# A change to a kernel

A Trainium2 kernel in raw Bass for eight cores. Each change is traced through the code before it is run; then its result is given, and at the end why.

## The inputs

From the reference program:

~~~python
kernel_name = 'mk_conv_preact_d1_conv_nchw192_9b1ea6'
_drawn_inputs = setup_inputs
def setup_inputs(seed: int = 0):
    np.random.seed(seed)
    _w = jnp.asarray
    def _rec_inputs():
        import jax
        import jax.numpy as jnp
        _gk = jax.random.key(seed)
        x = -0.0002221 + 1 * jax.random.normal(jax.random.fold_in(_gk, 1), (2, 192, 256, 256), jnp.float32)
        return x
    x = _rec_inputs()
    def _L0_conv_setup():
        import jax, jax.numpy as jnp
        import numpy as np
        DIM = 192
        HEADS = 8
        EPS = 1e-12
        def _l2norm(t):
            n = jnp.sqrt(jnp.sum(t * t, axis=-1, keepdims=True))
            return t / jnp.maximum(n, EPS)
        key = jax.random.key(seed)
        k1, k2, k3, k4 = jax.random.split(key, 4)
        b, c, h, w = (2, DIM, 256, 256)
        x = jax.random.normal(k1, (b, c, h, w), dtype=jnp.float32)
        qkv_w = jax.random.normal(k2, (3 * c, c), dtype=jnp.float32) * (1.0 / np.sqrt(c))
        dw_w = jax.random.normal(k3, (3 * c, 1, 3, 3), dtype=jnp.float32) * (1.0 / 3.0)
        proj_w = jax.random.normal(k4, (c, c), dtype=jnp.float32) * (1.0 / np.sqrt(c))
        temperature = jnp.ones((HEADS, 1, 1), dtype=jnp.float32)
        return {'x': x, 'qkv_w': qkv_w, 'dw_w': dw_w, 'proj_w': proj_w, 'temperature': temperature}
    _L0_conv_all = _L0_conv_setup()
    _L0_conv_in = {k: v for k, v in _L0_conv_all.items() if k in ('qkv_w', 'dw_w', 'proj_w', 'temperature', )}
    del _L0_conv_all
    return {
        "x": x,
        "L0_conv_qkv_w": _L0_conv_in["qkv_w"],
        "L0_conv_dw_w": _L0_conv_in["dw_w"],
        "L0_conv_proj_w": _L0_conv_in["proj_w"],
        "L0_conv_temperature": _L0_conv_in["temperature"],
    }
def setup_inputs(seed=0):
    import zlib
    import numpy as np
    out = dict(_drawn_inputs(seed))
    spreads = {'L0_conv_temperature': (1.0, 0.2)}
    factors = {}
    for name, (base, spread) in spreads.items():
        noise = np.random.default_rng([zlib.crc32(name.encode()), seed]).standard_normal(out[name].shape)
        drawn = base * np.exp(spread * noise) if base else spread * noise
        out[name] = jnp.asarray(drawn.astype(out[name].dtype))
    for name, factor in factors.items():
        out[name] = (out[name] * factor).astype(out[name].dtype)
    return out
~~~

## The kernel

This version passes the check below. Parts that the changes do not touch are left out, as marked.

~~~python
from contextlib import ExitStack
import numpy as np
from concourse import mybir
ALU = mybir.AluOpType
ACT = mybir.ActivationFunctionType
F32 = mybir.dt.float32
AX_X = mybir.AxisListType.X
CORES = 8
P = 128
BATCH, C, H, W = 2, 192, 256, 256
HEADS, HC = 8, 24
CHUNKS = 8
ROWS1 = H // CHUNKS
ROW_GROUPS, CHUNK_GROUPS = 2, 2
ROWS2 = ROWS1 // ROW_GROUPS
OWN = CHUNKS // CHUNK_GROUPS
REST = C - P
SETS1, SETS2 = ROWS1 + 2, ROWS2 + 2
# ... lines 19 to 22 left out
EXTRA = GROUP - HC
OUT_COLS = W + W // 2
LATE_HEADS = [6, 7, 4, 5]
HALF_HEADS = {"rest": [6, 7, 6, 7], "extra": [4, 5, 4, 5]}
GROUPS = 32
GN_EPS, NORM_EPS = 1e-5, 1e-12
BN = 512
GN_ROWS = 16
GN_CHUNK = GN_ROWS * W
# ... lines 32 to 37 stand in the diff
DMA = 16
TAPS = [(dy, dx) for dy in range(3) for dx in range(3)]
LAST = len(TAPS) - 1
CHUNK_HALVES, ROW_PAIRS = "own chunks, others", "even rows, odd rows"
TILES = {"k0": (8, C, None), "q0": (4, 0, None), "k_rest": (4, C + P, CHUNK_HALVES), "q_rest": (4, P, ROW_PAIRS),
         "v0": (8, 2 * C, None), "v_rest": (4, 2 * C + P, CHUNK_HALVES)}
NAMES = list(TILES)
SLOTS = {name: n for name, (n, _, _) in TILES.items()}
STAGE1, STAGE2 = NAMES[:4], NAMES[4:]
FIRST_SLOT = {name: sum(SLOTS[m] for m in NAMES[:i]) for i, name in enumerate(NAMES)}
ALL_SLOTS = sum(SLOTS.values())
QK_SLOTS = sum(SLOTS[m] for m in STAGE1)
USED_BY = {"k0": "v0", "q0": "v_rest"}
# ... lines 51 to 58 stand in the diff
    return tap_count(m, ROWS2 - 1, k) + half * (len(TAPS) - products(m, ROWS2 - 1))
def made(m, r, n):
    return sum(products(m, i) for i in range(r)) + n + 1
def added(m, r, n):
    return sum(products(m, i) - 1 for i in range(r) if products(m, i)) + n
U_RING = {"k0": 4, "q0": 4, "k_rest": 4, "q_rest": 2}
def u_schedule():
    def fills(g):
        tiles = STAGE2 if g >= SETS1 else ["q_rest"] + DVE_TILES if g % 2 else DVE_TILES
# ... lines 68 to 79 stand in the diff
    for r in range(ROWS1 + 1):
        if r:
            order += [(m, r - 1, j) for m in DVE_TILES for j in range(SLOTS[m] // 2)]
            if r % 2:
                order += [("row_pair", r - 1, 1)] + [("q_rest", r - 1, j) for j in range(2)]
        if r < ROWS1:
            if r % 2 == 0:
                order += [("row_pair", r, 0)]
            if r == 2:
                order += [("bias", 0, 0)]
    return order
def late_schedule():
    order = [("attn", 0, j) for j in range(4)]
# ... lines 93 to 98 stand in the diff
def attended_in(r):
    if r < 2:
        return []
    return [r - 2] if r < CAUGHT_UP else [r - 2, r - 1] if r == CAUGHT_UP else [r - 1]
def parted(r, fills):
    return [fills] if r == 2 else [fills[n:n + 2] for n in range(0, len(fills), 2)]
def conv_preact_core(nc, x_img, x_k, x_v, x_own, w_qkv_t, taps_in, proj_in, temperature, ident_in, group_avg_in, group_sel_in,
                     edge_mask_in, out):
# ... lines 107 to 112 stand in the diff
        return u_index[g, tile, SLOTS[tile] // 2 - 1] + 1
    def set_count(g):
        return max(n for f, n in u_index.items() if f[0] == g or f[:2] == (g + 1, "q_rest")) + 1
    def first_set(tile):
        return 0 if tile in STAGE1 else SETS1
    k_norms = nc.dram_tensor("k_norms", [C, CHUNKS], F32).ap()
    q_norms = nc.dram_tensor("q_norms", [C, OWN], F32).ap()
    with ExitStack() as ctx:
        nc.disable_value_cache = True
        ctx.enter_context(nc.allow_non_contiguous_dma("norms of a few KB are permuted"))
        def sb(name, shape, dt=F32):
            return ctx.enter_context(nc.sbuf_tensor(name, shape, dt))
        def sem(name):
            return ctx.enter_context(nc.semaphore(name))
# ... lines 127 to 131 left out
        gn = sb("gn", [P, 16])
# ... lines 133 to 144 left out
        conv_mem = sb("conv_mem", [P, 36, W])
        group_avg = conv_mem[:, 34, 0:P]
# ... lines 147 to 152 left out
        product_mem = sb("product_mem", [P, 16, W])
# ... lines 154 to 158 left out
        result_slots = result[:, :, :, :].rearrange("p q s w -> p (q s w)").rearrange("p (s w) -> p s w", w=W)
        conv = {"k0": two(0, 8) + [result_slots[:, 0:8]], "q0": two(16, 4) + [result_slots[:, 8:12]],
                "k_rest": two(24, 4) + [logits_mem[:, 0:4 * W].rearrange("p (s w) -> p s w", w=W)],
                "q_rest": [conv_mem[:, 32:36]] * 3,
                "v0": two(0, 8) + [conv_mem[:, 24:32], qk_mem[:, 2 * HEADS * W:].rearrange("p (s w) -> p s w", s=8)],
# ... lines 164 to 169 stand in the diff
            return conv[m][(r - 1) % 4] if r else conv[RING_OF[m]][(ROWS1 + r) % 3]
        k_t = qk_mem[:, 0:2 * C * CHUNKS].rearrange("p (x c s) -> p x c s", x=2, s=CHUNKS)
# ... lines 172 to 177 stand in the diff
        at_half = {"rest": at[:, CHUNKS:CHUNKS + OWN], "extra": at[:, CHUNKS + OWN:]}
        attended = [qk_mem[:, n * HEADS * W:(n + 1) * HEADS * W].rearrange("p (b w) -> p b w", b=4) for n in range(2)]
        proj = u_mem[:, u_start["k_rest"]:u_start["k_rest"] + HEADS * C].rearrange("p (h o) -> p h o", h=HEADS)
        v_extra = [u_mem[:, a:a + OWN * W].rearrange("p (s w) -> p s w", w=W)
                   for a in (u_start["k_rest"] + HEADS * C, u_start["k_rest"] + HEADS * C + OWN * W)]
        psum = ctx.enter_context(nc.psum_tensor("psum", [P, 8, BANK], F32))
        def small_bank(f):
            return psum[:, 2 + small_index[f] % 2, :]
        def late_bank(f):
            if f[:2] == ("projected", LAST_ROW) and f[2] >= 2:
                return psum[:, f[2] - 2, :]
            return psum[:, 2 + late_index[f] % LATE_BANKS, :]
# ... lines 190 to 196 stand in the diff
        product_made = {m: sem(f"product_made_{m}") for m in PRODUCTS}
        product_added = {m: sem(f"product_added_{m}") for m in PRODUCTS}
        taps_done = {m: sem(f"taps_done_{m}") for m in NAMES}
        small_ready, small_evac = sem("small_ready"), sem("small_evac")
        squared = sem("squared")
        scores_done = sem("scores_done")
        sums_ready, roots_ready, norms_ready, norm_step = sem("sums_ready"), sem("roots_ready"), sem("norms_ready"), sem("norm_step")
        norms_stored, scales_loaded = sem("norms_stored"), sem("scales_loaded")
        logits_ready, max_ready, exps_ready, soft_step, attn_ready = (sem("logits_ready"), sem("max_ready"), sem("exps_ready"),
                                                                     sem("soft_step"), sem("attn_ready"))
        proj_loaded, at_zeroed, attn_transposed = sem("proj_loaded"), sem("at_zeroed"), sem("attn_transposed")
        extra_copied, last_copied = [sem("extra_copied0"), sem("extra_copied1")], sem("last_copied")
        half_attended, attended_made, projected, late_evac = (sem("half_attended"), sem("attended_made"), sem("projected"),
                                                              sem("late_evac"))
        input_copied = sem("input_copied")
        out_stored = [sem("out_stored0"), sem("out_stored1")]
# ... lines 213 to 215 left out
        def used(engine, m, r):
            engine.wait_ge(small_ready, small_index[m, r, SLOTS[m] // 2 - 1 if m != "q_rest" else 1] + 1)
            engine.wait_ge(squared, squared_at[m, r, SLOTS[m] // 4 - 1])
        block = ctx.enter_context(nc.Block())
        @block.sync
        def _(sp):
            x_gn = x_img.rearrange("c h w -> (c h) w").rearrange("(p r) w -> p r w", p=P)
            def gn_load(k):
                r, n = GN_PARTS[k]
                sp.dma_start(gn_in[k % GN_RING][:, 0:n * W], x_gn[:, r:r + n, :]).then_inc(gn_loaded[k % GN_RING], DMA)
            def load_set(g):
                if g >= 2:
                    sp.wait_ge(u_ready, set_count(g - 2))
                source, t = (x_k, g) if g < SETS1 else (x_v, g - SETS1)
                sp.dma_start(x_ring[:, g % 2, :, :], source[:, t, :, :]).then_inc(x_loaded[g % 2], DMA)
            for k in range(GN_RING):
                gn_load(k)
            for k in range(GN_RING, len(GN_PARTS)):
                sp.wait_ge(gn_read, k - GN_RING + 1)
                gn_load(k)
            for tile, source in ((group_avg[:, :], group_avg_in), (group_sel[:, :, :], group_sel_in),
                                 (w_main[:, :], w_qkv_t[0:P, :]), (w_rest[0:REST, :], w_qkv_t[P:C, :]),
# ... lines 238 to 247 stand in the diff
                load_set(g)
                if g % 2 and 5 <= g < 5 + 2 * ROWS2:
                    copy_input((g - 5) // 2)
            def load_proj():
                sp.wait_ge(taps_done["k_rest"], tap_count("k_rest", ROWS1 - 1, LAST))
                sp.dma_start(proj, proj_in).then_inc(proj_loaded, DMA)
            v0_extra = [((GROUP * j + HC, OWN * half), REST * half + (EXTRA * j if j < 3 else GROUP)) for half in range(2) for j in range(4)]
            v_rest_extra = [((REST * half + GROUP * j + HC, 0), REST * half + GROUP + EXTRA * (j + 1)) for half in range(2) for j in range(2)]
            def copy_extra(r, tile, sources, copied, px=slice(0, W)):
                for rows, to in sources:
                    sp.dma_start(v_extra[r % 2][to:to + EXTRA, :, px],
                                 conv_of(tile, r)[rows[0]:rows[0] + EXTRA, rows[1]:rows[1] + OWN, px]).then_inc(copied, DMA)
            def gather_extra(r):
                if r >= 2:
                    sp.wait_ge(attended_made, 4 * (r - 1))
                sp.wait_ge(taps_done["v0"], tap_count("v0", r, LAST))
                copy_extra(r, "v0", v0_extra, extra_copied[r % 2])
                sp.wait_ge(taps_done["v_rest"], tap_count("v_rest", r, LAST))
# ... lines 266 to 269 left out
                    sp.wait_ge(taps_done["v0"], half_taps("v0", e, LAST))
                    copy_extra(LAST_ROW, "v0", v0_extra, copied, slice(P * e, P * (e + 1)))
                    sp.wait_ge(taps_done["v_rest"], half_taps("v_rest", e, LAST))
                    copy_extra(LAST_ROW, "v_rest", v_rest_extra, copied, slice(P * e, P * (e + 1)))
            def store_norms():
                sp.wait_ge(norms_ready, 1)
                inv = nrm[:, 3]
                at = FIRST_SLOT
# ... lines 278 to 282 left out
                sp.dma_start(q_norms[P:C, :], inv[0:REST, at["q_rest"]:at["q_rest"] + OWN]).then_inc(norms_stored, DMA)
                sp.wait_ge(norms_stored, 5 * DMA)
                sp.dma_start(row_scale[:, :], q_norms.rearrange("(h c) s -> (c s) h", h=HEADS)).then_inc(scales_loaded, DMA)
                sp.wait_ge(small_ready, small_index["row_pair", ROWS1 - 2, 1] + 1)
                sp.dma_start(u_mem[0:LQ, u_start["q_rest"]:u_start["q_rest"] + HEADS * LK],
                             k_norms.rearrange("(o c) s -> o (c s)", o=1).partition_broadcast(LQ)).then_inc(scales_loaded, DMA)
# ... lines 289 to 298 left out
            for q in range(2):
                sp.wait_ge(out_stored[q], DMA * ROWS2 // 2)
        @block.gpsimd
# ... lines 302 to 312 stand in the diff
                if r == 0:
                    pool.wait_ge(input_copied, DMA * ROWS2)
# ... lines 315 to 322 stand in the diff
                if r == 1:
                    pool.wait_ge(logits_ready, 1)
                    pool.memset(at, 0.0).then_inc(at_zeroed, 1)
# ... lines 326 to 329 left out
        def _(pe):
            pe.wait_ge(consts_loaded, CONSTS * DMA)
            pe.wait_ge(gn_dve, 1)
            pe.matmul(psum[:, 0, 0:2], group_avg[:, :], gn[:, 0:2], start=True, stop=True).then_inc(gn_pe, 1)
# ... lines 334 to 339 stand in the diff
                for i, m in enumerate(tiles, at):
                    n, col, halves = TILES[m]
                    rows, parts = (REST, 2) if halves else (P, 1)
                    for half in range(parts):
                        bias = bank[rows * half:rows * (half + 1), i:i + 1]
                        pe.matmul(bias, w_main[:, col:col + rows], gn_shift[:, 0:1], start=True, stop=False)
                        mm = pe.matmul(bias, w_rest[0:REST, col:col + rows], gn_shift[0:REST, 1:2], start=False, stop=True)
                return mm
            biases(STAGE1[:1], psum[:, 2, :]).then_inc(gn_pe, 1)
            seen = set()
            def first_conv(fills):
                for pair in (fills[n:n + 2] for n in range(0, len(fills), 2)):
                    last = []
                    for g, m, j in pair:
                        f = u_index[g, m, j]
# ... lines 355 to 364 stand in the diff
                            parts = [(bank[REST * half:REST * (half + 1)], REST, OWN * half + s, g) for half in range(2)]
                        elif halves == ROW_PAIRS:
                            parts = [(bank[REST * half:REST * (half + 1)], REST, s, g - 1 + half) for half in range(2)]
                        for to, width, s, x_set in parts:
                            pe.matmul(to, w_main[:, col:col + width], x_ring[:, x_set % 2, s:s + 3:2, :], start=True, stop=False)
                        last.append((parts, col))
                    for parts, col in last:
                        for to, width, s, x_set in parts:
                            rows, slot = slice(REST * (s % 2), REST * (s % 2 + 1)), CHUNKS + s // 2
                            mm = pe.matmul(to, w_rest[rows, col:col + width], x_ring[rows, x_set % 2, slot:slot + 2, :],
                                           start=False, stop=True)
                        mm.then_inc(u_ready, 1)
# ... lines 377 to 379 left out
            def convolve_row_pair(r, j):
# ... lines 381 to 385 left out
                for n in range(6):
                    ahead, dx = n // 3, n % 3
# ... lines 388 to 419 left out
            def by_pixels(r, fills):
# ... lines 421 to 429 left out
                first_conv(groups[4])
                if r % 2 == 0:
                    convolve_row_pair(r, 1)
                    to_pixels("q_rest", r, (0, 1))
# ... lines 434 to 442 stand in the diff
                    by_pixels(r - 1, step_fills1[r])
                else:
                    first_conv(step_fills1[0])
                if r == 0:
                    convolve_row_pair(r, 0)
                if r == 2:
                    free_small(("bias", 0, 0))
                    biases(STAGE2, small_bank(("bias", 0, 0))).then_inc(small_ready, 1)
# ... lines 451 to 453 left out
            def transpose_attn():
# ... lines 455 to 457 left out
                for j in range(4):
                    bank = late_bank(("attn", 0, j))
# ... lines 460 to 469 left out
            def attend_main(n):
                v0 = conv_of("v0", n)
# ... lines 472 to 480 left out
            def attend_half(n, phase):
# ... lines 482 to 487 left out
                for s in range(OWN):
                    for j in range(4):
                        part = "rest" if (j < 2) == (phase == 0) else "extra"
                        to = j if phase == 0 else (j + 2) % 4
# ... lines 492 to 496 left out
            def project(n):
                if n == 0:
                    pe.wait_ge(proj_loaded, DMA)
                order = [(h, j, half) for j in range(4) for half, h in enumerate((j, LATE_HEADS[j]))]
# ... lines 501 to 520 left out
            def attend_last(e):
                r, px, late = LAST_ROW, slice(P * e, P * (e + 1)), slice(W + P * e, W + P * (e + 1))
                v0, v_rest, extra = conv_of("v0", r), conv_of("v_rest", r), v_extra[r % 2]
                pe.wait_ge(taps_done["v0"], half_taps("v0", e, LAST))
# ... lines 525 to 530 left out
                pe.wait_ge(taps_done["v_rest"], half_taps("v_rest", e, LAST))
# ... lines 532 to 535 left out
                for phase in range(2):
                    if phase:
                        pe.wait_ge(half_attended, 4 * (r + 1 + e))
                    for s in range(OWN):
                        for j in range(4):
                            rest = (j < 2) == (phase == 0)
                            to = j if phase == 0 else (j + 2) % 4
# ... lines 543 to 547 left out
            def project_last(e):
                r = LAST_ROW
                order = [(h, j, half) for j in range(4) for half, h in enumerate((j, LATE_HEADS[j]))]
# ... lines 551 to 573 left out
            for r in range(1, ROWS2):
                parts = parted(r, step_fills2[r])
# ... lines 576 to 593 left out
        def _(act):
            def take_u(fills):
                for g, m, j in fills:
                    if g == SETS1 and j == 0:
                        act.wait_ge(bias_ready, 5)
                    if g == 0 and m == STAGE1[1] and j == 0:
                        act.wait_ge(bias_ready, 4)
                    f, t = u_index[g, m, j], g - first_set(m)
                    place = g % 4 if m != "q_rest" else g // 2 % 2
                    if j == 0 and g >= 4:
                        before = g - 4
                        if m == "q_rest":
                            act.wait_ge(small_ready, small_index["row_pair", before - 1, 1] + 1)
                        else:
                            tile, row, rows = (RING_OF[m], before, ROWS1) if before < SETS1 else (m, before - SETS1, ROWS2)
                            if row >= rows:
                                act.wait_ge(taps_done[tile], tap_count(tile, rows - 1, 5 if row == rows else LAST))
                            else:
                                if products(tile, row):
                                    act.wait_ge(product_made[tile], made(tile, row, products(tile, row) - 1))
                                row, k = (row - 1, 5) if products(tile, row) == 3 else (row, 2)
                                act.wait_ge(taps_done[tile], tap_count(tile, row, k))
# ... lines 616 to 622 stand in the diff
                        for s in range(2):
                            slot = FIRST_SLOT[m] + s0 + 2 * s
                            ins = act.activation(rows[:, s], bank[:, s], ACT.Identity, bias=edge_bias[:, edge, slot:slot + 1])
                    else:
                        i = NAMES.index(m)
                        ins = act.activation(rows, bank, ACT.Identity, bias=u_bias[:, i:i + 1])
                    ins.then_inc(u_evac, 1)
            def take_pixels(m, r, fills):
                for j in fills:
# ... lines 632 to 634 left out
                    if m == "k0":
                        to = k_t[:, j // 2, 0:P, 4 * (j % 2):4 * (j % 2 + 1)]
                    elif m == "k_rest":
                        to = k_t[:, j, P:C, :].rearrange("p c (e s) -> p c e s", e=2)
                    elif m == "q0":
                        to = q_t[:, r % 2, j, 0:P, :]
                    else:
                        to = q_t[:, :, j, P:C, :]
                    if m == "k_rest":
                        bank = small_bank(f).rearrange("p (s e c) -> p c e s", s=OWN, e=2)
                    elif m == "q_rest":
                        bank = small_bank(f).rearrange("p (s q c) -> p q c s", s=OWN, q=2)
                    else:
                        bank = small_bank(f).rearrange("p (s c) -> p c s", s=to.shape[2])
# ... lines 649 to 657 left out
            def square(m, r):
                if m in DVE_TILES:
                    act.wait_ge(taps_done[m], tap_count(m, r, LAST))
                if m == "q_rest":
                    act.wait_ge(small_evac, small_index["row_pair", r, 1] + 1)
                at = r // 2 if m == "q_rest" else r
                for s in range(SLOTS[m]):
                    n = squared_at[m, r, s // 4] - 1
                    if s % 4 == 0 and n:
                        act.wait_ge(squared, n)
                    slot = FIRST_SLOT[m] + s
                    ins = act.activation(junk[:, s % 4, :], conv_of(m, r)[:, s, :], ACT.Square, accum_out=sq_part[:, slot, at:at + 1])
                    if s % 4 == 3:
                        ins.then_inc(squared, 1)
# ... lines 672 to 684 left out
            def product(m, r, n):
                g, i = first_set(m) + r, NAMES.index(m)
                act.wait_ge(u_evac, u_count(g, m))
# ... lines 688 to 693 stand in the diff
                        act.wait_ge(product_added[tile], DMA * (added(tile, row, last) - 1))
                    to = product_of[m]
                act.activation(to, u[m][:, g % 4, :, n:n + W], ACT.Identity, scale=taps[:, i, n:n + 1]).then_inc(product_made[m], 1)
            def begin_products(tiles, r):
                for m in tiles:
                    product(m, r, 0)
# ... lines 700 to 706 stand in the diff
            act.wait_ge(bias_ready, 2)
            act.wait_ge(pads_zeroed, 1)
# ... lines 709 to 751 stand in the diff
                if r % 2 == 0:
                    take_row_pair(r, 1)
                    take_pixels("q_rest", r, (0, 1))
                    square("q_rest", r)
                elif r + 1 < ROWS1:
# ... lines 757 to 762 stand in the diff
                else:
                    take_u(step_fills1[0])
                    begin_products(DVE_TILES, r + 2)
                    take_row_pair(r, 0)
                if r == 2:
                    act.wait_ge(small_ready, small_index["bias", 0, 0] + 1)
                    act.activation(u_bias[:, len(STAGE1):], small_bank(("bias", 0, 0))[:, 0:len(STAGE2)], ACT.Identity).then_inc(small_evac, 1)
# ... lines 770 to 787 left out
            def take_out(n):
                if n >= 2:
                    act.wait_ge(out_stored[n % 2], DMA * (n // 2))
# ... lines 791 to 796 left out
                    ins = act.activation(logits[:, h, :], logits[:, h, :], ACT.Exp, bias=soft[:, 1, h:h + 1],
                                         accum_out=soft[:, 2, h:h + 1])
                ins.then_inc(exps_ready, 1)
# ... lines 800 to 807 stand in the diff
                if r == 2:
                    take_attn()
                for i, n in enumerate(attended_in(r)):
# ... lines 811 to 831 left out
            act.wait_ge(out_stored[r % 2], DMA * (r // 2))
            act.wait_ge(projected, 12 * r + 16)
            for s in range(2):
# ... lines 835 to 840 stand in the diff
                for j in range(n * W // BN):
# ... lines 842 to 849 stand in the diff
            dve.wait_ge(gn_pe, 1)
            dve.wait_ge(gn_dve, 1)
            dve.tensor_copy(gn[:, 4:5], psum[:, 0, 0:1]).then_inc(gn_step, 1)
            dve.tensor_tensor(gn[:, 2:3], gn[:, 0:1], psum[:, 0, 0:1], ALU.subtract).then_inc(gn_step, 1)
            dve.wait_ge(gn_step, 2)
            dve.scalar_tensor_tensor(gn[:, 5:6], gn[:, 2:3], gn[:, 2:3], gn[:, 1:2], ALU.mult, ALU.add).then_inc(gn_dve, 1)
            dve.wait_ge(gn_pe, 2)
            group = psum[:, 1, 0:4].rearrange("p (k v) -> p v k", v=2)
            dve.tensor_scalar(gn[:, 6:8], group[:, 1], GN_EPS, None, ALU.add).then_inc(gn_dve, 1)
            dve.tensor_scalar(gn_shift[:, :], group[:, 0], -1.0, None, ALU.mult)
            dve.wait_ge(gn_act, 1)
            dve.reciprocal(gn[:, 10:12], gn[:, 8:10]).then_inc(gn_step, 1)
            dve.wait_ge(gn_step, 3)
            dve.tensor_tensor(gn[:, 10:12], gn[:, 10:12], gn[:, 6:8], ALU.mult).then_inc(gn_step, 1)
            dve.wait_ge(gn_step, 4)
            dve.tensor_tensor(gn[:, 10:12], gn[:, 10:12], gn[:, 8:10], ALU.add).then_inc(gn_step, 1)
            dve.wait_ge(gn_step, 5)
            dve.tensor_scalar(gn[:, 12:14], gn[:, 10:12], 0.5, None, ALU.mult).then_inc(gn_step, 1)
            dve.wait_ge(gn_step, 6)
            dve.reciprocal(gn_scale[:, :], gn[:, 12:14]).then_inc(gn_dve, 1)
            dve.wait_ge(consts_loaded, CONSTS * DMA)
# ... lines 871 to 877 stand in the diff
                for i, m in list(enumerate(STAGE1))[part]:
# ... lines 879 to 884 stand in the diff
                for dx in range(3):
                    k = TAPS.index((2 * ahead, dx))
                    ins = dve.tensor_scalar(pair_diag[:, ahead, dx, :], ident[:, :], taps[:, i, k:k + 1], None, ALU.mult)
# ... lines 888 to 895 left out
            def half_tap(m, half, k):
                g, (dy, dx), first = SETS1 + LAST_ROW, TAPS[k], products(m, LAST_ROW)
                px = slice(P * half, P * (half + 1))
                acc = conv_of(m, LAST_ROW)[:, :, px]
                if k > first:
                    dve.wait_ge(taps_done[m], half_taps(m, half, k - 1))
                elif half == 0:
                    dve.wait_ge(product_added[m], DMA * added(m, LAST_ROW, k - 1))
                if dx == 0 and dy == 2:
                    dve.wait_ge(u_evac, u_count(g + dy, m))
                i = NAMES.index(m)
                dve.scalar_tensor_tensor(acc, u[m][:, (g + dy) % 4, :, dx + P * half:dx + P * (half + 1)], taps[:, i, k:k + 1], acc, ALU.mult,
                                         ALU.add).then_inc(taps_done[m], 1)
            def tap(m, r, k):
                g, (dy, dx) = first_set(m) + r, TAPS[k]
                acc = conv_of(m, r)
                if k == products(m, r):
                    if k:
                        dve.wait_ge(product_added[m], DMA * added(m, r, k - 1))
                else:
                    dve.wait_ge(taps_done[m], tap_count(m, r, k - 1))
                if dx == 0 and (dy == 2 or r == 0) or (k == products(m, r) and r == 0):
# ... lines 918 to 932 stand in the diff
                        if k >= products(m, r):
                            tap(m, r, k)
            def small(ins, semaphore, n):
                ins.then_inc(semaphore, 1)
                dve.wait_ge(semaphore, n)
            def sum_squares():
# ... lines 939 to 943 left out
                dve.tensor_tensor(sumsq[0:REST, a:], sumsq[0:REST, a:], odd_sumsq[:, :], ALU.add).then_inc(sums_ready, 1)
            def norms():
# ... lines 946 to 952 left out
            def make_logits():
                dve.wait_ge(scores_done, ROWS1)
                dve.wait_ge(scales_loaded, 2 * DMA)
# ... lines 956 to 961 left out
                dve.tensor_scalar(soft[:, 1], soft[:, 0], -1.0, None, ALU.mult).then_inc(max_ready, 1)
            def divide():
                dve.wait_ge(exps_ready, 1)
# ... lines 965 to 981 stand in the diff
                dve.tensor_copy(result[:, LAST_ROW % 2, s, :], late_bank(("projected", LAST_ROW, s))[:, 0:OUT_COLS]).then_inc(late_evac, 1)
def chunk_order(group):
    own = list(range(OWN * group, OWN * (group + 1)))
    return own + [s for s in range(CHUNKS) if s not in own]
def v_channels():
    main = [list(range(HC * h, HC * (h + 1))) for h in range(HEADS)]
    extra = main[4] + main[5]
    parts = [main[h] + extra[EXTRA * n:EXTRA * (n + 1)] for n, h in enumerate((0, 1, 2, 3, 6, 7))]
# ... lines 990 to 994 left out
        for half in range(2):
# ... lines 996 to 1004 left out
def kernel(x, L0_conv_qkv_w, L0_conv_dw_w, L0_conv_proj_w, L0_conv_temperature):
# ... lines 1006 to 1008 left out
    group_avg = np.where(p[:, None] // 4 == p[None, :] // 4, 0.25, 0.0).astype(np.float32)
# ... lines 1010 to 1016 left out
    for m in NAMES:
        _, col, halves = TILES[m]
# ... lines 1019 to 1036 left out
    for b in range(BATCH):
        for chunk_group in range(CHUNK_GROUPS):
            order = chunk_order(chunk_group)
# ... lines 1040 to 1063 left out
~~~

## The check

Each version is built for the chip and then run in the instruction-level simulator with its race detector on. The run must end, and the outputs must be finite and agree with the reference within bounds. A version can fail by a data race, a semaphore race, a deadlock, NaN or inf, wrong values, a read of memory that it has not written, or a refusal by the build. The simulator fills memory that was never written with NaN and refuses most reads of bytes that still belong to an earlier tile. The race detector takes semaphore waits and drains, with what follows from them, as order. Queue order serves between TensorE's matmuls and transposes, except in the row-tile case below; on another engine it does not order a compute instruction's write after an earlier compute instruction's read, whatever the distance. It also counts as data races, when nothing orders them, two engines on one PSUM bank and 32-partition quadrant, reads included; two matmuls from different row tiles of one tiling mode into one bank and quadrant; and two Pool instructions in which different Q7 cores both read or both write the same 16 partitions, the cores being counted from each operand's start partition. A wait on an engine's compute instruction covers its earlier compute instructions. Most reads of SBUF or PSUM bytes last written under another tensor's name are refused, padding included.

## Change 1, to the kernel above

~~~diff
--- before.py
+++ after.py
@@ -32,6 +32,8 @@
 GN_PER_PARTITION = C * H // P
 GN_PARTS = [(r, GN_ROWS) for r in range(0, GN_PER_PARTITION, GN_ROWS)][:-1] + [
     (GN_PER_PARTITION - 16, 8), (GN_PER_PARTITION - 8, 4), (GN_PER_PARTITION - 4, 4)]
+FOLD_AFTER = 17
+FOLDED = 6 * sum(n for _, n in GN_PARTS[:FOLD_AFTER]) * W // BN - 3
 X_SLOTS = CHUNKS + CHUNKS // 2
 GN_RING = 4
 BANK = 512
@@ -51,8 +53,9 @@
 RING_OF = {v: k for k, v in USED_BY.items()} | {m: m for m in STAGE1}
 DVE_TILES = ["k0", "q0", "k_rest"]
 PRODUCTS = {m: 2 for m in DVE_TILES + STAGE2}
+PRODUCTS["v_rest"] = 3
 def products(m, r):
-    return 0 if m in DVE_TILES and r == 0 else PRODUCTS[m]
+    return 0 if r == 0 else min(2, PRODUCTS[m]) if r == 1 else PRODUCTS[m]
 def tap_count(m, r, k):
     return sum(len(TAPS) - products(m, n) for n in range(r)) + k - products(m, r) + 1
 def half_taps(m, half, k):
@@ -68,12 +71,11 @@
         return [(g, m, j) for m in tiles for j in range(SLOTS[m] // 2)]
     first1 = fills(0) + fills(1) + fills(2)
     steps1 = [fills(r + 3) for r in range(ROWS1)]
-    steps1[-1] += fills(SETS1 + 1) + fills(SETS1 + 2)
+    steps1[-1] += fills(SETS1 + 1)
     steps2 = [fills(SETS1 + r + 3) if r + 3 < SETS2 else [] for r in range(ROWS2 + 1)]
+    steps2[0] = fills(SETS1 + 2) + steps2[0]
     return first1, steps1, steps2
 def fill_groups(r, fills):
-    if r + 1 == ROWS1:
-        return [[], [], [], fills[:2], fills[2:]]
     return [fills[2 * n:2 * n + 2] for n in range(4)] + [fills[8:]]
 def small_fill_schedule():
     order = []
@@ -93,6 +95,8 @@
     for n in range(ROWS2):
         order += [(what, n, j) for what in ("attended", "projected") for j in range(4)]
     return order
+FIRST_BANKS = [0, 1, 6, 7]
+WARM_UP = 7
 CAUGHT_UP = ROWS2 - 1
 LAST_ROW = ROWS2 - 1
 LATE_BANKS = 6
@@ -107,6 +111,7 @@
     first_fills1, step_fills1, step_fills2 = u_schedule()
     u_order = first_fills1 + sum(step_fills1, []) + sum(step_fills2, [])
     u_index = {f: n for n, f in enumerate(u_order)}
+    u_banks = [FIRST_BANKS[n % len(FIRST_BANKS)] if n < len(first_fills1) else n % 2 for n in range(len(u_order))]
     small_index = {f: n for n, f in enumerate(small_fill_schedule())}
     late_index = {f: n for n, f in enumerate(late_schedule())}
     def u_count(g, tile):
@@ -164,6 +169,7 @@
                 "v_rest": two(16, 4) + [conv_mem[:, 32:36], junk[:, :, :]]}
         product_of = {"k0": product_mem[:, 0:8], "q0": product_mem[:, 8:12], "k_rest": product_mem[:, 12:16],
                       "v0": product_mem[:, 0:8], "v_rest": product_mem[:, 8:12]}
+        v_rest_products = [product_mem[:, 8:12], product_mem[:, 12:16]]
         def conv_of(m, r):
             if m in STAGE1:
                 return conv[m][r % 3]
@@ -172,6 +178,7 @@
         q_t = qk_mem[:, 2 * C * CHUNKS:].rearrange("p (q x c s) -> p q x c s", q=2, x=2, s=OWN)
         gn_in = [u_mem[:, GN_CHUNK * q:GN_CHUNK * (q + 1)] for q in range(GN_RING)]
         bn = qk_mem[:, 0:GN_PER_PARTITION * W // BN * 6].rearrange("p (k s) -> p k s", s=6)
+        bn_stats = bn.rearrange("p k s -> p (k s)")
         k_scale = u_mem[0:LQ, u_start["q_rest"]:u_start["q_rest"] + HEADS * LK].rearrange("p (h n) -> p h n", h=HEADS)
         at = u_mem[:, u_start["q_rest"]:u_start["q_rest"] + 2 * CHUNKS * P].rearrange("p (s n) -> p s n", n=P)
         at_main = at[:, 0:CHUNKS]
@@ -190,7 +197,7 @@
         consts_loaded, late_consts_loaded = sem("consts_loaded"), sem("late_consts_loaded")
         gn_loaded = [sem(f"gn_loaded{q}") for q in range(GN_RING)]
         gn_read, gn_step, gn_dve = sem("gn_read"), sem("gn_step"), sem("gn_dve")
-        gn_pe, gn_act = sem("gn_pe"), sem("gn_act")
+        gn_pe, gn_act, bn_folded = sem("gn_pe"), sem("gn_act"), sem("bn_folded")
         weights_scaled, bias_ready, pads_zeroed, diag_made = sem("weights_scaled"), sem("bias_ready"), sem("pads_zeroed"), sem("diag_made")
         x_loaded = [sem("x_loaded0"), sem("x_loaded1")]
         u_ready, u_evac = sem("u_ready"), sem("u_evac")
@@ -238,10 +245,10 @@
                                  (w_rest[REST:P, :], w_qkv_t[P:C, :]), (edge_mask[:, :, :], edge_mask_in)):
                 sp.dma_start(tile, source).then_inc(consts_loaded, DMA)
             load_set(0)
-            load_set(1)
             for tile, source in ((taps[:, :, :], taps_in), (ident[:, :], ident_in),
                                  (temp[:, :], temperature.partition_broadcast(LQ))):
                 sp.dma_start(tile, source).then_inc(late_consts_loaded, DMA)
+            load_set(1)
             def copy_input(r):
                 sp.dma_start(out[:, r], x_own[:, r]).then_inc(input_copied, DMA)
             for g in range(2, SETS1 + 4):
@@ -302,11 +309,14 @@
         def _(pool):
             def add_product(m, r, n):
                 pool.wait_ge(product_made[m], made(m, r, n))
-                pool.dma_start(conv_of(m, r), product_of[m], accum_op=ALU.add).then_inc(product_added[m], DMA)
+                if m == "v_rest" and n == 2:
+                    pool.wait_ge(product_added[m], DMA * added(m, r, 1))
+                source = v_rest_products[n - 1] if m == "v_rest" else product_of[m]
+                pool.dma_start(conv_of(m, r), source, accum_op=ALU.add).then_inc(product_added[m], DMA)
             def add_products(tiles, r):
                 for n in range(1, max(PRODUCTS[m] for m in tiles)):
                     for m in tiles:
-                        if n < PRODUCTS[m]:
+                        if n < products(m, r):
                             add_product(m, r, n)
             def add_out(r):
                 pool.wait_ge(late_evac, late_index["projected", r, 3] + (5 if r == LAST_ROW else 1))
@@ -315,8 +325,7 @@
                 pool.dma_start(out[:, r], result[:, r % 2], accum_op=ALU.add).then_inc(out_stored[r % 2], DMA)
             for r in range(1, ROWS1):
                 add_products(DVE_TILES, r)
-            for r in range(2):
-                add_products(STAGE2, r)
+            add_products(STAGE2, 1)
             for r in range(ROWS2 + 1):
                 if r + 2 < ROWS2:
                     add_products(STAGE2, r + 2)
@@ -334,6 +343,8 @@
             pe.wait_ge(gn_dve, 2)
             pe.matmul(psum[:, 1, 0:2], group_sel[:, 0, :], gn[:, 4:6], start=True, stop=True)
             pe.matmul(psum[:, 1, 2:4], group_sel[:, 1, :], gn[:, 4:6], start=True, stop=True).then_inc(gn_pe, 1)
+            for n in range(WARM_UP):
+                pe.matmul(psum[:, 7, 0:W], group_avg[:, :], conv_mem[:, 35, :], start=n == 0, stop=n + 1 == WARM_UP)
             pe.wait_ge(gn_dve, 4)
             pe.wait_ge(weights_scaled, 2)
             def biases(tiles, bank, at=0):
@@ -355,10 +366,11 @@
                         if g not in seen:
                             seen.add(g)
                             pe.wait_ge(x_loaded[g % 2], DMA * (g // 2 + 1))
-                        if f >= 2:
-                            pe.wait_ge(u_evac, f - 1)
+                        before = [n for n in range(f) if u_banks[n] == u_banks[f]]
+                        if before:
+                            pe.wait_ge(u_evac, before[-1] + 1)
                         n, col, halves = TILES[m]
-                        bank = psum[:, f % 2, :]
+                        bank = psum[:, u_banks[f], :]
                         s = 4 * (j // 2) + j % 2
                         parts = [(bank, P, s, g)]
                         if halves == CHUNK_HALVES:
@@ -434,9 +446,9 @@
                 elif r + 1 < ROWS1:
                     convolve_row_pair(r + 1, 0)
                 make_scores(r)
-            first_conv(first_fills1[:2])
+            first_conv(first_fills1[:4])
             biases(STAGE1[1:], psum[:, 3, :], 1).then_inc(gn_pe, 1)
-            first_conv(first_fills1[2:])
+            first_conv(first_fills1[4:])
             pe.wait_ge(bias_ready, 4)
             for r in range(ROWS1):
                 if r:
@@ -616,7 +628,7 @@
                     act.wait_ge(u_ready, f + 1)
                     s0 = 4 * (j // 2) + j % 2
                     rows = u[m][:, place, s0:s0 + 3:2, 1:W + 1]
-                    bank = psum[:, f % 2, :].rearrange("p (s w) -> p s w", s=2)
+                    bank = psum[:, u_banks[f], :].rearrange("p (s w) -> p s w", s=2)
                     first = 1 if m == "q_rest" else 0
                     if t in (first, (SETS1 if m in STAGE1 else SETS2) - 1):
                         edge = 0 if t == first else 1
@@ -688,6 +700,14 @@
                 if n == 0:
                     free_conv(m, r)
                     to = conv_of(m, r)
+                elif m == "v_rest":
+                    if added(m, r, 0):
+                        act.wait_ge(product_added[m], DMA * added(m, r, 0))
+                    else:
+                        act.wait_ge(product_added["q0"], DMA * added("q0", ROWS1 - 1, PRODUCTS["q0"] - 1))
+                    if n == 2 and r == 2:
+                        act.wait_ge(product_added["k_rest"], DMA * added("k_rest", ROWS1 - 1, PRODUCTS["k_rest"] - 1))
+                    to = v_rest_products[n - 1]
                 else:
                     tile, row, last = (m, r, n) if m in STAGE1 or added(m, r, n) > 1 else (RING_OF[m], ROWS1 - 1, PRODUCTS[RING_OF[m]])
                     if added(tile, row, last) > 1:
@@ -700,7 +720,7 @@
                     product(m, r, 1)
             def end_products(tiles, r):
                 for m in tiles:
-                    for n in range(2, PRODUCTS[m]):
+                    for n in range(2, products(m, r)):
                         product(m, r, n)
             act.wait_ge(gn_dve, 3)
             act.activation(gn[:, 8:10], gn[:, 6:8], ACT.Sqrt).then_inc(gn_act, 1)
@@ -709,43 +729,29 @@
             act.wait_ge(late_consts_loaded, LATE_CONSTS * DMA)
             n = u_count(1, DVE_TILES[-1])
             take_u(first_fills1[:n])
-            begin_products(DVE_TILES, 1)
-            taken, n = n, u_count(2, DVE_TILES[0])
-            take_u(first_fills1[taken:n])
-            end_products(DVE_TILES, 1)
-            take_u(first_fills1[n:])
+            product("k0", 1, 0)
+            take_u(first_fills1[n:n + 2])
+            product("k0", 1, 1)
+            take_u(first_fills1[n + 2:n + 4])
+            product("q0", 1, 0)
+            product("q0", 1, 1)
+            take_u(first_fills1[n + 4:n + 6])
+            product("k_rest", 1, 0)
+            product("k_rest", 1, 1)
+            take_u(first_fills1[n + 6:])
             def take_step(r, fills):
                 groups = fill_groups(r, fills)
-                if r + 1 == ROWS1:
-                    square("k0", r)
-                    square("q0", r)
                 take_u(groups[0])
                 take_pixels("k0", r, (0, 1))
-                if r + 2 < ROWS1:
-                    end_products(DVE_TILES[:1], r + 2)
                 take_u(groups[1])
                 take_pixels("k0", r, (2, 3))
-                if r + 2 == ROWS1:
-                    product("v0", 0, 0)
-                elif r + 2 < ROWS1:
-                    end_products(DVE_TILES[1:], r + 2)
                 take_u(groups[2])
-                if r + 2 == ROWS1:
-                    product("v0", 0, 1)
                 take_pixels("q0", r, (0, 1))
-                if r + 1 < ROWS1:
-                    square("k0", r)
-                if r + 2 == ROWS1:
-                    product("v_rest", 0, 0)
+                square("k0", r)
                 take_u(groups[3])
                 take_pixels("k_rest", r, (0, 1))
-                if r + 1 < ROWS1:
-                    square("q0", r)
-                if r + 2 == ROWS1:
-                    product("v_rest", 0, 1)
+                square("q0", r)
                 take_u(groups[4])
-                if r + 2 == ROWS1:
-                    begin_products(STAGE2, 1)
                 square("k_rest", r)
                 if r + 3 < ROWS1:
                     begin_products(DVE_TILES[:1], r + 3)
@@ -757,6 +763,9 @@
                     take_row_pair(r + 1, 0)
                 if r + 3 < ROWS1:
                     begin_products(DVE_TILES[1:], r + 3)
+                elif r + 2 >= ROWS1:
+                    begin_products(STAGE2, r + 3 - ROWS1)
+                    end_products(STAGE2, r + 3 - ROWS1)
             for r in range(ROWS1):
                 if r:
                     take_step(r - 1, step_fills1[r])
@@ -800,8 +809,6 @@
             take_step(ROWS1 - 1, step_fills2[0])
             act.wait_ge(sums_ready, 1)
             act.activation(nrm[:, 0], sumsq[:, :], ACT.Sqrt).then_inc(roots_ready, 1)
-            begin_products(STAGE2, 2)
-            end_products(STAGE2, 2)
             for r in range(1, ROWS2):
                 parts = parted(r, step_fills2[r])
                 take_u(sum(parts[0:1], []))
@@ -835,6 +842,13 @@
                 act.activation(result[:, r % 2, s, :], late_bank(("projected", r, s))[:, 0:OUT_COLS], ACT.Identity).then_inc(late_evac, 1)
         @block.vector
         def _(dve):
+            def fold(parts, chunks):
+                dve.wait_ge(gn_read, parts)
+                dve.bn_aggr(gn[:, 0:2], bn_stats[:, 0:6 * chunks]).then_inc(bn_folded, 1)
+                dve.wait_ge(bn_folded, 1)
+                dve.memset(bn_stats[:, FOLDED:FOLDED + 1], float(BN * chunks)).then_inc(bn_folded, 1)
+                dve.tensor_copy(bn_stats[:, FOLDED + 1:FOLDED + 2], gn[:, 0:1]).then_inc(bn_folded, 1)
+                dve.tensor_scalar(bn_stats[:, FOLDED + 2:FOLDED + 3], gn[:, 1:2], float(BN * chunks), None, ALU.mult).then_inc(bn_folded, 1)
             at = 0
             for k, (_, n) in enumerate(GN_PARTS):
                 dve.wait_ge(gn_loaded[k % GN_RING], DMA * (k // GN_RING + 1))
@@ -842,8 +856,11 @@
                     ins = dve.bn_stats(bn[:, at, :], gn_in[k % GN_RING][:, BN * j:BN * (j + 1)])
                     at += 1
                 ins.then_inc(gn_read, 1)
+                if k + 1 == FOLD_AFTER:
+                    fold(k + 1, at)
             dve.wait_ge(gn_read, len(GN_PARTS))
-            dve.bn_aggr(gn[:, 0:2], bn.rearrange("p k s -> p (k s)")).then_inc(gn_dve, 1)
+            dve.wait_ge(bn_folded, 4)
+            dve.bn_aggr(gn[:, 0:2], bn_stats[:, FOLDED:]).then_inc(gn_dve, 1)
             rows = u_mem[:, :].rearrange("p (r w) -> p r w", w=PAD)
             dve.memset(rows[:, :, 0:1], 0.0)
             dve.memset(rows[:, :, PAD - 1:PAD], 0.0).then_inc(pads_zeroed, 1)
@@ -871,7 +888,7 @@
             dve.wait_ge(gn_dve, 4)
             dve.tensor_scalar(w_main[:, :], w_main[:, :], gn_scale[:, 0:1], None, ALU.mult).then_inc(weights_scaled, 1)
             dve.tensor_scalar(w_rest[:, :], w_rest[:, :], gn_scale[:, 1:2], None, ALU.mult).then_inc(weights_scaled, 1)
-            for part, bank in ((slice(0, 1), 2), (slice(1, len(STAGE1)), 3)):
+            def biases(part, bank):
                 dve.wait_ge(gn_pe, 3 + part.start)
                 dve.tensor_copy(u_bias[:, part], psum[:, bank, part]).then_inc(bias_ready, 1)
                 dve.wait_ge(bias_ready, 1 + 2 * part.start)
@@ -879,6 +896,7 @@
                     slots = slice(FIRST_SLOT[m], FIRST_SLOT[m] + SLOTS[m])
                     ins = dve.tensor_scalar(edge_bias[:, :, slots], edge_mask[:, :, slots], u_bias[:, i:i + 1], None, ALU.mult)
                 ins.then_inc(bias_ready, 1)
+            biases(slice(0, 1), 2)
             dve.wait_ge(late_consts_loaded, LATE_CONSTS * DMA)
             i = NAMES.index("q_rest")
             for ahead in range(2):
@@ -918,15 +936,20 @@
                     dve.wait_ge(u_evac, u_count(g + dy, m))
                 i = NAMES.index(m)
                 if k == 0:
+                    if m in STAGE2:
+                        used(dve, RING_OF[m], ROWS1 - 3)
                     dve.tensor_scalar(acc, u[m][:, (g + dy) % 4, :, dx:dx + W], taps[:, i, k:k + 1], None, ALU.mult).then_inc(
                         taps_done[m], 1)
                     return
                 dve.scalar_tensor_tensor(acc, u[m][:, (g + dy) % 4, :, dx:dx + W], taps[:, i, k:k + 1], acc, ALU.mult,
                                          ALU.add).then_inc(taps_done[m], 1)
-            for dy in range(3):
-                for m in DVE_TILES:
-                    for dx in range(3):
-                        tap(m, 0, 3 * dy + dx)
+            def first_row(tiles, done=0):
+                order = [(m, 3 * dy + dx) for dy in range(3) for m in tiles for dx in range(3)]
+                for m, k in order[done:]:
+                    tap(m, 0, k)
+            tap("k0", 0, 0)
+            biases(slice(1, len(STAGE1)), 3)
+            first_row(DVE_TILES, 1)
             for r in range(1, ROWS1):
                 for k in range(len(TAPS)):
                     for m in DVE_TILES:
@@ -965,17 +988,17 @@
                 small(dve.reciprocal(soft[:, 3], soft[:, 2]), soft_step, 3)
                 dve.tensor_tensor(logits[:, :, :], logits[:, :, :],
                                   soft[:, 3].rearrange("p (h o) -> p h o", o=1).to_broadcast([LQ, HEADS, LK]), ALU.mult).then_inc(attn_ready, 1)
-            later = {(1, 2): sum_squares, (1, 3): norms, (1, LAST): make_logits, (2, 4): divide}
-            for r in range(LAST_ROW):
+            later = {(1, 3): sum_squares, (1, 4): norms, (2, 3): make_logits, (2, 6): divide}
+            first_row(STAGE2)
+            for r in range(1, LAST_ROW):
                 order = [(m, k) for k in range(len(TAPS)) for m in STAGE2 if k >= products(m, r)]
                 for m, k in order:
                     tap(m, r, k)
                     if m == STAGE2[-1] and (r, k) in later:
                         later[r, k]()
             for half in range(2):
-                for k in range(products("v0", LAST_ROW), len(TAPS)):
-                    for m in STAGE2:
-                        half_tap(m, half, k)
+                for m, k in [(m, k) for k in range(len(TAPS)) for m in STAGE2 if k >= products(m, LAST_ROW)]:
+                    half_tap(m, half, k)
             dve.wait_ge(out_stored[LAST_ROW % 2], DMA * (LAST_ROW // 2))
             dve.wait_ge(projected, 12 * LAST_ROW + 16)
             for s in range(2, OWN):
~~~

### Trace

1. Hunks in order.
 - Constants: `FOLD_AFTER`, `FOLDED` index the bn statistics in `qk_mem`.
 - `PRODUCTS["v_rest"] = 3`; `products` gives 0 at r=0 and at most 2 at r=1.
 - Schedule: set SETS1+2 moves from `steps1[-1]` to `steps2[0]`; `fill_groups` loses its special case.
 - `FIRST_BANKS`/`u_banks`: the first fills use PSUM banks 0, 1, 6, 7.
 - `v_rest_products`: `product_mem` 8:12 and 12:16.
 - `bn_stats` view, `bn_folded` semaphore, `load_set(1)` after the late constants.
 - Pool: third product, no row 0 of stage 2. PE: seven warm-up matmuls into bank 7; bias split after four fills.
 - ACT: product order, new buffer waits. DVE: `fold`, split `biases`, row 0 by taps alone, `later` moved, half-tap order.

2. Fold. GN_PER_PARTITION = 192·256/128 = 384. GN_PARTS is 23 parts of 16 rows, then 8, 4, 4. After 17 parts, 272 rows give 136 chunks and 816 floats, so FOLDED = 813, the last triple. The final aggregate reads 813 to 1152, 339 floats, 113 triples. The count 69632, the mean and variance·count are written in that order, which is right if a triple is (count, mean, count·variance). The Trainium skill does not give the format; the 512-element chunk's six values agree with two such triples.

3. Does a fold write race a read? `dve.wait_ge(gn_read, parts)` covers the statistics; `dve.wait_ge(bn_folded, 1)` holds the three writes behind the aggregate. The last aggregate overwrites `gn[:, 0:2]`, which the copy and multiply read; `dve.wait_ge(bn_folded, 4)` stands before it. Later `bn_stats` go to other bytes.

4. Warm-up. It reads `conv_mem[:, 35, :]`, 256 floats. Is that written? `group_avg` is `conv_mem[:, 34, 0:P]`; `group_sel` has 2·P = 256 columns, exactly one slot, but its definition is left out. Slot 35 fits, and `pe.wait_ge(consts_loaded, CONSTS * DMA)` precedes. The later ACT write of q_rest into slots 32:36 follows a wait on a later PE instruction, which covers these reads. Bank 7 has no other reader then, and fill 3 restarts it.

5. Banks. `first_fills1` holds 8+10+8 = 26 fills. Fills 0 to 3 use 0, 1, 6, 7; fill 4 waits `u_evac` 1; fill 24 is bank 0, 25 bank 1. Fill 26 has bank 0, previous user 24, wait 25. That wait also covers fills 22 and 23 in banks 6 and 7 before the row loop's scores. Fill parity equals `s % 2`, since every tile has an even number of fills, so each bank keeps one row tile. ACT uses the same `u_banks[f]`.

6. Banks 0 and 1 were read by DVE for the norm; `pe.wait_ge(gn_dve, 4)` comes after those reads.

7. Bias split: can it hang? PE issues fills 0 to 3 with no evacuation wait, then raises `gn_pe` to 4. ACT takes the four k0 fills with `bias_ready` 2. DVE `tap("k0", 0, 0)` needs `u_evac` 4, which arrives; `biases(slice(1, ...), 3)` waits `gn_pe` 4 and raises `bias_ready` to 3 and 4. ACT's fill 4 (q0) waits for 4. PE retains `pe.wait_ge(bias_ready, 4)` before small fills reuse bank 3. No cycle.

8. ACT start. n = u_count(1, "k_rest") = 18; slices 18:20, 20:22, 22:24, 24:26 cover every fill in order. Row 1 products read set 1, already taken.

9. Stage 2 sets. `step_fills1[31]` is sets 34 and 35, 12 fills; `step_fills2[0]` is 36 and 37. Set 34 waits k0 products and tap (30,2); set 35 tap (31,2); 36 tap (31,5); 37 (31,8). DVE reaches these using sets up to 33, taken earlier. Set 38 replaces set 34: v row 0 has no products, wait tap (0,2). Set 40 replaces 36: v_rest row 2 has three products, so `made(...)` and tap (1,5), the last DVE reader. Each is right.

10. Row 0 destination. `conv_of(v0, 0)` is k0 ring 32%3 = 2, whose last k0 row is 29. `used(dve, RING_OF[m], ROWS1 - 3)` is row 29, both the pixels and squares. The square order k0, q0, k_rest is unchanged, so those counts stand. At k=0 `tap` waits `u_evac` since r is 0.

11. Products of rows 1 and 2. take_step(30) ends with row 1, its sets 35 taken within; take_step(31) with row 2, set 36 likewise. v0 row 1: `added` = 1, so k0 total 32-1 = 31 DMAs. v_rest row 1: q0 `added(31,1)` = 31. Row 2 n=1 waits `added(2,0)` = 1; n=2 additionally waits k_rest 31 before first touching 12:16. Row 3 waits `added(3,0)` = 3, covering both buffers.

12. Pool. Row 2 of v_rest: made 4 for n=1, made 5 for n=2; the second add waits 16·`added(2,1)` = 32, so two accumulates never overlap on one destination. Can a `product_added` wait be met by other increments? Row r+1's add needs its product, which ACT makes only after row r's adds landed. The sequence is strict.

13. DVE v_rest at r≥2 starts with k=3 and waits `added(r,2)`; row 2 gives 3, that is 48. Set g+1 was waited for as dy=2 of the previous row. `half_tap` uses the same functions, and k order per tile is ascending.

14. `later` keys: (1,3), (1,4), (2,3), (2,6) all occur for v_rest, with k≥2 at row 1 and k≥3 at row 2. ACT waits `sums_ready` after row 2 products, which of Pool's stage 2 adds need only row 1's. Tap (2,3) needs Pool's row 2 adds, issued at Pool's r=0, before its `logits_ready` wait at r=1. Tap (2,6) needs set 38, taken in ACT's r=1. No cycle in the printed lines.

15. The ACT loop for later rows is largely left out; whether it calls `end_products` is unseen, although the removed row 2 lines called both functions. `free_conv` is unseen too.

16. No fault follows from the printed code. The riskiest new access is the third v_rest product in slots 12:16, closed by the `product_added["k_rest"]` wait and by `added(m, r, 0)`; next is the warm-up read of slot 35. The forecast is a pass, with the odd-triple aggregate and unseen lines as remaining risk.

Verdict before the run: it passes the check (chance of passing: 77 in 100).

### Result

The version passed the check. It also gave the right result on a Trainium2 chip.

## Why change 1 passed

A near version failed with a data race:

~~~text
RaceCondition: Single-core race (core 0)
READ(conv_mem) without proper synchronization with prior op WRITE(conv_mem) that updates product_added_v_rest to 32, but this READ only waited on product_added_v_rest >= 16. Both are SDMA packets (numbered per (queue, engine) ring, over the whole run, in the order their producers registered them): prior is packets on SWDGE queue 0 (qPoolDynamic) engines 0,1,2,3,4,5,6,7,8,9,10,11,12,13,14,15 (#96 on engine 0); current is packets on SWDGE queue 0 (qPoolDynamic) engines 0,1,2,3,4,5,6,7,8,9,10,11,12,13,14,15 (#97 on engine 0): same ring (engine 0), but no packet from #96 up to (not including) #97  [cut]
[cut]
~~~

From that version to this one:

~~~diff
--- before.py
+++ after.py
@@ -310,4 +310,6 @@
             def add_product(m, r, n):
                 pool.wait_ge(product_made[m], made(m, r, n))
+                if m == "v_rest" and n == 2:
+                    pool.wait_ge(product_added[m], DMA * added(m, r, 1))
                 source = v_rest_products[n - 1] if m == "v_rest" else product_of[m]
                 pool.dma_start(conv_of(m, r), source, accum_op=ALU.add).then_inc(product_added[m], DMA)
@@ -987,5 +989,5 @@
                 dve.tensor_tensor(logits[:, :, :], logits[:, :, :],
                                   soft[:, 3].rearrange("p (h o) -> p h o", o=1).to_broadcast([LQ, HEADS, LK]), ALU.mult).then_inc(attn_ready, 1)
-            later = {(1, 3): sum_squares, (1, 4): norms, (2, 2): make_logits, (2, 6): divide}
+            later = {(1, 3): sum_squares, (1, 4): norms, (2, 3): make_logits, (2, 6): divide}
             first_row(STAGE2)
             for r in range(1, LAST_ROW):
@@ -996,7 +998,6 @@
                         later[r, k]()
             for half in range(2):
-                for k in range(products("v0", LAST_ROW), len(TAPS)):
-                    for m in STAGE2:
-                        half_tap(m, half, k)
+                for m, k in [(m, k) for k in range(len(TAPS)) for m in STAGE2 if k >= products(m, LAST_ROW)]:
+                    half_tap(m, half, k)
             dve.wait_ge(out_stored[LAST_ROW % 2], DMA * (LAST_ROW // 2))
             dve.wait_ge(projected, 12 * LAST_ROW + 16)
~~~

The near version broke at the third v_rest product. From row 2 on, two accumulating DMAs add into one `conv_of("v_rest", r)`: n=1 from `product_mem` 8:12 and n=2 from 12:16. The separate sources let ACT make the second product before the first add has landed, because ACT waits only for `added(m, r, 0)`.

In row 2 that count is 1, so 16. The n=1 add raises `product_added_v_rest` to 1+1 = 2, so 32. The near version's message gives these numbers: a READ of `conv_mem` on the Pool queue that waited only for 16, against a WRITE that brings the semaphore to 32. The pair is the n=2 accumulate's read of its destination and the n=1 accumulate's write.

This version adds `pool.wait_ge(product_added[m], DMA * added(m, r, 1))`, which is 32 in row 2, so the second add is issued after the first has landed. The other two hunks repair faults that the message does not report. v_rest takes no tap at k=2 in row 2, so under the key `(2, 2)` `make_logits` would never be called; and the old half-tap loop started at `products("v0", LAST_ROW)` = 2, so it would add v_rest's tap 2 a second time.

The deciding rule is on a skill page: the Trainium skill's DMA page says that one queue or engine does not order two DMAs, and that an accumulate beside another write of the same bytes can lose that write. The message's "same ring" remark agrees. The near version on a chip: not run.

The trace in hindsight. Step 12 decided it: made 4 for n=1, made 5 for n=2, and a wait of 32 between the two adds. These recount correctly, as do 813 and 113 triples in step 2, 26 fills in step 5, row 29 in step 10, 31 adds in step 11 and 48 in step 13. Step 16 ranked other accesses as riskier than this pair, although step 12 had closed it. Step 2 rested on a guess at the `bn_aggr` format; the right result on the chip supports it. Steps 4 and 15 named left-out lines: slot 35's bytes, `free_conv`, the later ACT rows. The pass shows no fault there that the check catches.

To carry over. When a change gives accumulating DMAs into one destination separate source buffers, check that each add still waits for the full semaphore count of the add before it: a wait that only guarded the shared source no longer orders them, and the queue does not.
